# A change to a kernel

A Trainium2 kernel in Tile for eight cores. Each change is traced through the code before it is run; then its result is given, and at the end why.

## The inputs

From the reference program:

~~~python
kernel_name = 'mk_flamingo_gated_d1_seqx_r8_b3ad37'
~~~

The reference program's inputs, by name, type and shape, before any split over the cores:

~~~text
x: bfloat16 [4, 256, 256]
ctx_1024: bfloat16 [4, 256, 128]
g_xattn: bfloat16 [1]
g_ffn: bfloat16 [1]
L0_xattn_in_proj_w: bfloat16 [256, 128]
L0_xattn_conv_w: bfloat16 [256, 4]
L0_xattn_conv_b: bfloat16 [256]
L0_xattn_x_proj_w: bfloat16 [40, 256]
L0_xattn_dt_proj_w: bfloat16 [256, 8]
L0_xattn_dt_proj_b: bfloat16 [256]
L0_xattn_A_log: bfloat16 [256, 16]
L0_xattn_D: bfloat16 [256]
L0_ffn_gate_w: bfloat16 [8, 256]
L0_ffn_shared_wg: bfloat16 [352, 256]
L0_ffn_shared_wu: bfloat16 [352, 256]
L0_ffn_shared_wd: bfloat16 [256, 352]
L0_ffn_exp_wg: bfloat16 [8, 176, 256]
L0_ffn_exp_wu: bfloat16 [8, 176, 256]
L0_ffn_exp_wd: bfloat16 [8, 256, 176]
~~~

## The kernel

This version passes the check below.

~~~python
import numpy as np
import ml_dtypes
from concourse import mybir
from concourse.libnrt import (
    TRN2_NUM_CORES_PER_NODE,
    PhysicalAddress,
    get_dma_mask_from_physical,
    logical_to_physical_core_id,
)
from concourse.kernels.custom_comms.operand import DstId, remote_transfer
ACT = mybir.ActivationFunctionType
ALU = mybir.AluOpType
F32 = mybir.dt.float32
BF16 = mybir.dt.bfloat16
F32R = mybir.dt.float32r
POOL = mybir.EngineType.Pool
GROUPS = [list(range(8))]
ARMS = 4 * TRN2_NUM_CORES_PER_NODE
ALL = ("core_a", "core_b", "hbm")
BATCH = ("core_a", "core_b")
CUTS = ((0, 32), (32, 80), (80, 128))
FE, FS, FP = 176, 44, 224
FH = FP // 2
NE, NT = FE // 16, FP // 16
WG, WU, WD, WQ = 0, 1, 4 * NT, 6 * NT
WSLOT = 16 * WQ
FG = ((0, 4), (4, 8), (8, 11), (11, 14))
def input_shard_spec():
    return {
        "x": (BATCH, "hbm", None),
        "ctx_1024": (BATCH, None, None),
        "L0_xattn_dt_proj_w": ("hbm", None),
        "L0_xattn_dt_proj_b": ("hbm",),
        "L0_xattn_A_log": ("hbm", None),
            "L0_ffn_shared_wg": (ALL, None),
        "L0_ffn_shared_wu": (ALL, None),
        "L0_ffn_shared_wd": (ALL, None),
        "L0_ffn_exp_wg": (ALL, None, None),
        "L0_ffn_exp_wu": (ALL, None, None),
        "L0_ffn_exp_wd": (None, ALL, None),
    }
def _core(arm, rank):
    lg = arm.logical - arm.logical % 8 + rank
    return logical_to_physical_core_id(lg, arm.node_id_4 & 1, trn_type="TRN2")
def _engines(src, dst, n, taken=0):
    free = get_dma_mask_from_physical(src, dst) & ~taken
    mine = [e for e in range(16) if free >> e & 1][:n]
    assert len(mine) == n
    return sum(1 << e for e in mine)
def _send(arm, rank, engines, sem, src, dst):
    pa = PhysicalAddress.from_phys(_core(arm, rank))
    return remote_transfer(
        dst_ids=[DstId(rid=pa.rid, pnc=pa.pnc)],
        dma_engine_mask=engines,
        remote_sem=sem,
        src=src,
        dst=dst,
    )
def _constants():
    p = np.arange(128)
    m8 = (p[:, None] % 8 == np.arange(8)[None, :]).astype(np.float32)
    g16 = (p[:, None] // 8 == np.arange(16)[None, :]).astype(np.float32)
    return np.concatenate([m8, g16], axis=1).astype(ml_dtypes.bfloat16)
def kernel(tc, ins, outs):
    nc = tc.nc
    engines = {
        mybir.EngineType.PE,
        mybir.EngineType.Activation,
        mybir.EngineType.DVE,
        mybir.EngineType.Pool,
        mybir.EngineType.SP,
    }
    with tc.sbuf_pool(name="sb", bufs=1) as sb, tc.psum_pool(name="ps", bufs=1) as ps:
        with tc.manual_schedule(engines=engines):
            _kernel(tc, nc, ins, outs[0], sb, ps)
def _kernel(tc, nc, ins, out, sb, ps):
    x, ctx = ins["x"], ins["ctx_1024"]
    const_d = nc.inline_tensor(_constants(), name="kconst")
    def T(shape, dt, name, **k):
        return sb.tile(shape, dt, name=name, **k)
    def bank(tag, name, shape, dt=F32, bufs=None):
        return ps.tile(shape, dt, name=name, tag=tag, bufs=bufs)
    V, S, G, P = nc.vector, nc.scalar, nc.gpsimd, nc.tensor
    cw = T([128, 2, 4], BF16, "cw")
    win = T([128, 2, 128], BF16, "win")
    ctxn = T([128, 2, 128], BF16, "ctxn")
    xr = T([128, 256], BF16, "xr")
    xp = T([40, 256], BF16, "xp")
    dtw = T([128, 8], BF16, "dtw")
    cst = T([128, 24], BF16, "cst")
    sel = T([128, 16, 128], BF16, "sel")
    nw = [T([FH, 2, 256], BF16, f"nw{i}") for i in range(2)]
    nde = T([32, 8, FE], BF16, "nde")
    nds = T([32, 8, FP - FE], BF16, "nds")
    dmy = T([128, 256], BF16, "dmy")
    V.memset(dmy[:].bitcast(F32), 0.0)
    V.memset(nds[:, :, FS:], 0.0)
    for i in range(2):
        V.memset(nw[i][96:FH, 1, :].bitcast(F32), 0.0)
    alog = T([128, 16], BF16, "alog")
    gw = T([8, 256], BF16, "gw")
    cb = T([128, 2], BF16, "cb")
    dtb = T([128, 1], BF16, "dtb")
    gg = T([128, 2], BF16, "gg")
    dvec = T([128, 2], BF16, "dvec")
    nc.sync.dma_start(out=cw[:], in_=ins["L0_xattn_conv_w"].rearrange("(p a) k -> p a k", a=2))
    S.dma_start(out=win[:], in_=ins["L0_xattn_in_proj_w"].rearrange("(p a) d -> p a d", a=2))
    nc.sync.dma_start(out=ctxn[:], in_=ctx[0].rearrange("(p a) d -> p a d", a=2))
    nc.sync.dma_start(out=dtw[:], in_=ins["L0_xattn_dt_proj_w"][:, :])
    nc.sync.dma_start(out=xp[:], in_=ins["L0_xattn_x_proj_w"][:, :])
    for i, k in enumerate("gu"):
        we = ins[f"L0_ffn_exp_w{k}"][0]
        nc.sync.dma_start(out=nw[i][:, 0, :], in_=we[0:FH, :])
        nc.sync.dma_start(out=nw[i][0 : FE - FH, 1, :], in_=we[FH:FE, :])
        nc.sync.dma_start(out=nw[i][FE - FH : FE - FH + FS, 1, :], in_=ins[f"L0_ffn_shared_w{k}"][:, :])
        if not i:
            nc.sync.dma_start(out=xr[:], in_=x[0])
    nc.sync.dma_start(out=cst[:], in_=const_d[:, :])
    nc.sync.dma_start(out=nde[:], in_=ins["L0_ffn_exp_wd"].rearrange("r d f -> d r f"))
    nc.sync.dma_start(out=nds[:, :, 0:FS], in_=ins["L0_ffn_shared_wd"].rearrange("d (r f) -> d r f", r=8))
    nc.sync.dma_start(out=gw[:], in_=ins["L0_ffn_gate_w"][:, :])
    S.preload_act_table_set("silu_and_others")
    m8 = cst[:, 0:8]
    g16 = cst[:, 8:24]
    def warm(n, dst, first=True):
        for _ in range(n):
            P.matmul(dst, lhsT=dmy[:, 0:128], rhs=dmy[:, 0 : dst.shape[-1]], start=first, stop=first, skip_group_check=not first)
    ident = T([128, 128], BF16, "ident")
    G.memset(ident[:].bitcast(F32), 0.0)
    G.affine_select(
        out=ident[:], in_=ident[:], pattern=[[-1, 128]], compare_op=ALU.not_equal, fill=1.0, base=0, channel_multiplier=1
    )
    G.dma_start(out=cb[:], in_=ins["L0_xattn_conv_b"].rearrange("(p a) -> p a", a=2))
    G.dma_start(out=gg[:, 0:1], in_=ins["g_xattn"][:].partition_broadcast(128))
    G.dma_start(out=gg[:, 1:2], in_=ins["g_ffn"][:].partition_broadcast(128))
    G.dma_start(out=dtb[:], in_=ins["L0_xattn_dt_proj_b"].rearrange("(p o) -> p o", o=1))
    G.dma_start(out=alog[:], in_=ins["L0_xattn_A_log"][:, :])
    G.dma_start(out=dvec[:], in_=ins["L0_xattn_D"].rearrange("(p a) -> p a", a=2))
    ihb = T([128, 2, 128], BF16, "ihb")
    G.memset(ihb[:].bitcast(F32), 0.0)
    for arm in tc.SwitchCoreId([POOL], n=ARMS):
        h = arm.logical % 2
        for c in range(2):
            G.affine_select(
                out=ihb[:, c, :],
                in_=ihb[:, c, :],
                pattern=[[-1, 128]],
                compare_op=ALU.not_equal,
                fill=1.0,
                base=c - 128 * h,
                channel_multiplier=2,
            )
    ones = T([128, 1], F32, "ones")
    V.memset(ones[:], 1.0)
    nhalf = T([128, 1], F32, "nhalf")
    V.memset(nhalf[:], -0.5)
    epsc = T([128, 1], F32, "epsc")
    V.memset(epsc[:], 1e-5)
    ebase = T([128, 2], F32, "ebase")
    V.memset(ebase[:], float(np.exp(-1.0)))
    ebig = T([128, 16], F32, "ebig")
    V.memset(ebig[:], float(np.exp(1.0)))
    g16f = T([128, 16], F32, "g16f")
    io8 = T([128, 8], F32, "io8")
    dA = T([128, 16, 256], F32, "dA")
    V.memset(dA[:, :, 0:1], 0.0)
    mine = T([128, WSLOT], BF16, "mine")
    mq = mine[:].rearrange("p (i q) -> p i q", q=WQ)
    ctxT = T([128, 260], F32R, "ctxT")
    V.tensor_copy(out=ctxT[:, 0:4], in_=dmy[:, 0:4])
    every = T([128, 8, WSLOT], BF16, "every")
    yex = T([128, 2, 128], F32, "yex")
    fin = [T([hi - lo, 7, 256], BF16, f"fin{lo}") for lo, hi in CUTS]
    wb = bank("y", "wb", [128, 256])
    warm(10, wb[:])
    identf = T([128, 128], F32, "identf")
    V.tensor_copy(out=identf[:], in_=ident[:])
    centre = T([128, 2, 128], F32R, "centre")
    V.tensor_scalar(out=centre[:, 0, :], in0=ident[:], scalar1=-1.0 / 256, scalar2=None, op0=ALU.add)
    V.tensor_scalar(out=centre[:, 1, :], in0=ident[:], scalar1=0.0, scalar2=-1.0 / 256, op0=ALU.mult, op1=ALU.add)
    identr = T([128, 128], F32R, "identr")
    V.tensor_copy(out=identr[:], in_=ident[:])
    wdg = T([128, 2, 4, 128], BF16, "wdg")
    for c, lo, hi in ((0, 0, 2), (0, 2, 4), (1, 0, 4)):
        V.tensor_tensor(
            out=wdg[:, c, lo:hi],
            in0=ident[:].unsqueeze(1).to_broadcast([128, hi - lo, 128]),
            in1=cw[:, c, lo:hi].unsqueeze(2).to_broadcast([128, hi - lo, 128]),
            op=ALU.mult,
        )
    wT = T([128, 2, 512], F32R, "wT")
    ih = T([128, 2, 128], F32R, "ih")
    dD = T([128, 2, 128], F32R, "dD")
    ctp = bank("m", "ctp", [128, 256], BF16, 2)
    wps = [bank("a", f"wp{c}", [128, 512], bufs=2) for c in range(2)]
    for i in range(2):
        P.matmul(
            wps[0][:, 256 * i : 256 * i + 256],
            lhsT=win[:, 0, :],
            rhs=wdg[:, 0, 2 * i : 2 * i + 2].rearrange("p k e -> p (k e)"),
            start=True,
            stop=True,
        )
    for a in range(2):
        P.transpose(out=ctp[:, a * 128 : (a + 1) * 128], in_=ctxn[:, a, :], identity=ident[:])
    P.matmul(wps[1][:], lhsT=win[:, 1, :], rhs=wdg[:, 1].rearrange("p k e -> p (k e)"), start=True, stop=True)
    zst = T([128, 6], F32, "zst")
    zmv = T([128, 2], F32, "zmv")
    zrs = T([128, 1], F32, "zrs")
    znm = T([128, 1], F32, "znm")
    zmr = T([128, 1], F32, "zmr")
    zve = T([128, 1], F32, "zve")
    zd = T([128, 128], F32R, "zd")
    zs = T([128, 256], F32R, "zs")
    tg = T([128, 2], F32, "tg")
    u = T([128, 2, 256], F32R, "u")
    dtT = T([8, 128], BF16, "dtT")
    bcw = T([128, 2, 2, 16, 8], F32R, "bcw")
    w2 = T([128, 2, 128], F32R, "w2")
    xpe = xp[:].rearrange("r (p a) -> r a p", a=2)
    def conv(c):
        xc = bank("b", f"xc{c}", [128, 256], bufs=3)
        for k in range(4):
            P.matmul(xc[:], lhsT=wT[:, c, k * 128 : (k + 1) * 128], rhs=ctxT[:, 1 + k : 257 + k], start=k == 0, stop=k == 3)
        S.activation(out=u[:, c, :], in_=xc[:], func=ACT.Silu, bias=cb[:, c : c + 1])
    V.tensor_copy(
        out=ctxT[:, 4:260].rearrange("q (p a) -> q a p", a=2), in_=ctp[:].rearrange("q (a p) -> q a p", a=2)
    )
    for i in range(2):
        S.copy(out=wT[:, 0, 256 * i : 256 * i + 256], in_=wps[0][:, 256 * i : 256 * i + 256])
    for i in range(2):
        S.copy(out=wT[:, 1, 256 * i : 256 * i + 256], in_=wps[1][:, 256 * i : 256 * i + 256])
    S.activation(out=tg[:], in_=gg[:], func=ACT.Tanh)
    V.tensor_copy(out=ih[:], in_=ihb[:])
    conv(0)
    dtp = bank("m", "dtp", [8, 128], BF16, 2)
    P.transpose(out=dtp[:], in_=dtw[:], identity=ident[:])
    V.tensor_copy(out=dtT[:], in_=dtp[:])
    conv(1)
    S.preload_act_table_set("softplus")
    G.tensor_copy(
        out=sel[:].rearrange("e j (n i) -> e j n i", i=8),
        in_=ident[:].rearrange("e (j i) -> e j i", i=8).unsqueeze(2).to_broadcast([128, 16, 16, 8]),
    )
    w2p = bank("m", "w2p", [128, 2, 128], F32, 2)
    for c in range(2):
        P.matmul(w2p[:, c, :], lhsT=xpe[0:8, c, :], rhs=dtT[:], start=True, stop=True)
    xpt = bank("m", "xpt", [128, 2, 40], BF16, 2)
    for c in range(2):
        P.transpose(out=xpt[:, c, :], in_=xpe[:, c, :], identity=ident[0:40, 0:40])
    V.bn_stats(out=zst[:], in_=xr[:])
    V.tensor_scalar(out=zd[:], in0=identf[:], scalar1=tg[:, 0:1], scalar2=None, op0=ALU.mult)
    V.bn_aggr(out=zmv[:], in_=zst[:])
    V.tensor_copy(out=w2[:], in_=w2p[:])
    V.tensor_scalar(out=zve[:], in0=zmv[:, 1:2], scalar1=1e-5, scalar2=None, op0=ALU.add)
    dtf = T([128, 1], F32, "dtf")
    V.tensor_copy(out=dtf[:], in_=dtb[:])
    V.tensor_copy(out=g16f[:], in_=g16)
    for c in range(2):
        V.tensor_copy(
            out=bcw[:, c].rearrange("p w n i -> p (w n) i"), in_=xpt[:, c, 8:40].unsqueeze(2).to_broadcast([128, 32, 8])
        )
    wtps = []
    def turn(i):
        wtp = bank("a", f"wtp{i}", [128, 2, 2, FH], BF16, 2)
        wtps.append(wtp)
        for k in range(2):
            for a in range(2):
                P.transpose(out=wtp[:, k, a, :], in_=nw[i][:, a, k * 128 : (k + 1) * 128], identity=ident[0:FH, 0:FH])
    turn(0)
    def keep(i, copy):
        src = wtps[i][:].rearrange("p k a f -> p k (a f)")
        for o, n, lo, hi in ((2 * NE * i, NE, 0, FE), (4 * NE + 6 * i, 3, FE, FP)):
            copy(
                out=mq[:, :, o : o + 2 * n].rearrange("p i (k j) -> p k i j", k=2),
                in_=src[:, :, lo:hi].rearrange("p k (i j) -> p k i j", j=n),
            )
    aexp = T([128, 16], F32, "aexp")
    G.tensor_tensor(out=aexp[:], in0=ebig[:], in1=alog[:], op=ALU.pow)
    am = T([128, 16, 8], F32, "am")
    G.tensor_tensor(
        out=am[:],
        in0=aexp[:].unsqueeze(2).to_broadcast([128, 16, 8]),
        in1=m8.unsqueeze(1).to_broadcast([128, 16, 8]),
        op=ALU.mult,
    )
    dvf = T([128, 2], F32, "dvf")
    dp = bank("b", "dp", [128, 256], bufs=3)
    uo = bank("b", "uo", [128, 256], bufs=3)
    for c in range(2):
        P.matmul(dp[:], lhsT=w2[:, c, :], rhs=u[:, c, :], start=c == 0, stop=c == 1)
    for c in range(2):
        P.matmul(uo[:], lhsT=ih[:, c, :], rhs=u[:, c, :], start=c == 0, stop=c == 1)
    bcr = T([128, 2, 256], BF16, "bcr")
    bps = [bank("m", f"bp{w}", [128, 256], F32, 2) for w in range(2)]
    for w in range(2):
        for c in range(2):
            P.matmul(
                bps[w][:], lhsT=bcw[:, c, w].rearrange("p n i -> p (n i)"), rhs=u[:, c, :], start=c == 0, stop=c == 1
            )
    turn(1)
    arp = bank("y", "arp", [128, 16])
    P.matmul(arp[:], lhsT=am[:].rearrange("p n i -> p (n i)"), rhs=g16f[:], start=True, stop=True)
    uob = T([128, 256], BF16, "uob")
    delta = T([128, 256], BF16, "delta")
    arep = T([128, 16], F32, "arep")
    S.activation(out=delta[:], in_=dp[:], func=ACT.Softplus, bias=dtf[:])
    S.preload_act_table_set("exp_and_others")
    V.tensor_copy(out=uob[:], in_=uo[:])
    keep(0, V.tensor_copy)
    G.tensor_tensor(out=zrs[:], in0=zve[:], in1=nhalf[:], op=ALU.pow)
    G.tensor_tensor(out=znm[:], in0=zmv[:, 0:1], in1=zrs[:], op=ALU.mult)
    G.tensor_scalar(out=zmr[:], in0=znm[:], scalar1=-1.0, scalar2=None, op0=ALU.mult)
    G.tensor_copy(out=dvf[:], in_=dvec[:])
    for c in range(2):
        G.tensor_scalar(out=dD[:, c, :], in0=ihb[:, c, :], scalar1=dvf[:, c : c + 1], scalar2=None, op0=ALU.mult)
    du = T([128, 256], BF16, "du")
    V.tensor_tensor(out=du[:], in0=uob[:], in1=delta[:], op=ALU.mult)
    V.tensor_copy(out=bcr[:, 0, :], in_=bps[0][:])
    V.tensor_scalar(out=arep[:], in0=arp[:], scalar1=-1.0, scalar2=None, op0=ALU.mult)
    keep(1, V.tensor_copy)
    def gather_weights():
        with tc.collective(replica_groups=GROUPS, shared_outs=[every[:]], sems=1, stream="w") as cc:
            inc = cc.remote_dma_broadcast_einops(every[:], mine[:], remote_sem=cc.sems[0], repeat="R p f -> S p R f")
            cc.wait_inc(cc.sems[0], inc, acquire=[every[:]])
    dus = T([128, 16, 256], BF16, "dus")
    dbu = T([128, 16, 256], BF16, "dbu")
    hs = T([128, 16, 256], BF16, "hs")
    hc = T([128, 16, 256], BF16, "hc")
    groups = [[0], [1], [2]] + [[j, j + 1] for j in range(3, 15, 2)] + [[15]]
    NG = len(groups)
    on_dve = {0, 1}
    c_pool = {5, 6}
    drs, urs = {}, {}
    def js_of(g):
        return slice(groups[g][0], groups[g][-1] + 1)
    def flat(t, g):
        return t[:, js_of(g), :].rearrange("p j l -> p (j l)")
    def spread(tag, dst, src, g, bufs):
        dst[g] = bank(tag, f"{tag}r{g}", [128, len(groups[g]), 256], bufs=bufs)
        for i, j in enumerate(groups[g]):
            P.matmul(dst[g][:, i, :], lhsT=sel[:, j, :], rhs=src[:], start=True, stop=True)
    def drep(g):
        spread("a", drs, delta, g, 2)
    def urep(g):
        spread("b", urs, du, g, 3)
    def decay(g):
        for i, j in enumerate(groups[g]):
            S.activation(out=dA[:, j, 1:256], in_=drs[g][:, i, 1:256], func=ACT.Exp, scale=arep[:, j : j + 1])
    def bmul(g):
        brep = bcr[:, 0:1, :].to_broadcast([128, len(groups[g]), 256])
        if g in on_dve:
            V.tensor_tensor(out=dbu[:, js_of(g), :], in0=urs[g][:], in1=brep, op=ALU.mult)
        else:
            S.copy(out=dus[:, js_of(g), :], in_=urs[g][:])
            G.tensor_tensor(out=dbu[:, js_of(g), :], in0=dus[:, js_of(g), :], in1=brep, op=ALU.mult)
    def scan(g):
        V.tensor_tensor_scan(
            out=flat(hs, g), data0=flat(dA, g), data1=flat(dbu, g), initial=0.0, op0=ALU.mult, op1=ALU.add
        )
    def cmul(g):
        e = G if g in c_pool else V
        e.tensor_tensor(
            out=hc[:, js_of(g), :],
            in0=hs[:, js_of(g), :],
            in1=bcr[:, 1:2, :].to_broadcast([128, len(groups[g]), 256]),
            op=ALU.mult,
        )
    def ysum(g):
        for j in groups[g]:
            for t in range(2):
                P.matmul(
                    yT[:, t, 8 * j : 8 * j + 8],
                    lhsT=hc[:, j, t * 128 : (t + 1) * 128],
                    rhs=m8,
                    start=False,
                    stop=g == NG - 1,
                    skip_group_check=True,
                )
    zg = T([128, 256], F32, "zg")
    gT = T([128, 2, 8], F32R, "gT")
    gT0 = T([128, 2, 8], F32R, "gT0")
    tails = {g: [] for g in range(NG)}
    for g in (0, 1, 2, 3, 4, 5, 7, 8, 6):
        tails[min(g + 2 + 2 * (g in c_pool), NG - 1)].append(g)
    drep(0)
    decay(0)
    drep(1)
    decay(1)
    S.copy(out=bcr[:, 1, :], in_=bps[1][:])
    urep(0)
    urep(1)
    urep(2)
    bmul(0)
    bmul(1)
    bmul(2)
    for g in range(NG):
        if g + 2 < NG:
            drep(g + 2)
        if g + 3 < NG:
            urep(g + 3)
        if g:
            if g + 2 < NG:
                decay(g + 2)
            if g + 3 < NG:
                bmul(g + 3)
        else:
            bmul(3)
            decay(2)
        scan(g)
        if g == 1:
            wtd = bank("m", "wtd", [128, NT, 32], BF16, 2)
            for j in range(NT):
                src, n, o = (nde, NE, j) if j < NE else (nds, 3, j - NE)
                P.transpose(
                    out=wtd[:, j, :],
                    in_=src[:].rearrange("d r (i j) -> d (r i) j", j=n)[:, :, o],
                    identity=ident[0:32, 0:32],
                )
            S.copy(
                out=mq[:, :, WD:WQ].rearrange("p i (j e) -> p i j e", e=2),
                in_=wtd[:].rearrange("p j (i e) -> p i j e", e=2),
            )
        if g == 2:
            gather_weights()
        if g == 4:
            G.iota(io8[:], pattern=[[1, 8]], base=0, channel_multiplier=0, allow_small_or_imprecise_dtypes=True)
        if g == 3:
            gtp = bank("m", "gtp", [128, 2, 8], BF16, 2)
            for k in range(2):
                P.transpose(out=gtp[:, k, :], in_=gw[:, k * 128 : (k + 1) * 128], identity=ident[0:8, 0:8])
            S.copy(out=gT0[:], in_=gtp[:])
        if g == 5:
            gtc = bank("m", "gtc", [128, 2, 8], F32, 2)
            for k in range(2):
                for q in range(2):
                    P.matmul(
                        gtc[:, k, :],
                        lhsT=centre[:, 0 if q == k else 1, :],
                        rhs=gT0[:, q, :],
                        start=k == 0 and q == 0,
                        stop=k == 1 and q == 1,
                        skip_group_check=True,
                    )
        if g == 6:
            S.copy(out=gT[:], in_=gtc[:])
        if g == 7:
            S.preload_act_table_set("silu_and_others")
            S.activation(out=zs[:], in_=xr[:], func=ACT.Silu, scale=zrs[:], bias=zmr[:])
        if g and g - 1 not in c_pool:
            cmul(g - 1)
        if g - 1 in c_pool:
            cmul(g - 1)
        if g == 1:
            yT = bank("y", "yT", [128, 2, 128])
            for t in range(2):
                for c in range(2):
                    P.matmul(
                        yT[:, t, :],
                        lhsT=u[:, c, t * 128 : (t + 1) * 128],
                        rhs=dD[:, c, :],
                        start=t == 0 and c == 0,
                        stop=False,
                        skip_group_check=True,
                    )
        for q in tails[g]:
            if q == 8:
                ztp = bank("m", "ztp", [128, 256], F32, 2)
                for t in range(2):
                    ts = slice(t * 128, (t + 1) * 128)
                    P.matmul(ztp[:, ts], lhsT=zs[:, ts], rhs=zd[:], start=True, stop=True)
                S.copy(out=zg[:], in_=ztp[:])
            ysum(q)
        if 0 < g < NG - 1:
            warm(2 if g < 5 else 5 if g < 8 else 12, yT[:].rearrange("p t e -> p (t e)"), False)
    cmul(NG - 1)
    ysum(NG - 1)
    S.preload_act_table_set("abs_reciprocal_sqrt_and_small")
    yg = T([128, 2, 128], F32, "yg")
    V.tensor_tensor(out=yg[:], in0=yT[:], in1=zg[:].rearrange("p (t e) -> p t e", t=2), op=ALU.mult)
    wb2 = bank("a", "wb2", [128, 256], bufs=2)
    warm(16, wb2[:])
    with tc.collective(replica_groups=GROUPS, shared_outs=[yex[:]], sems=1, stream="y") as cc:
        for arm in tc.SwitchCoreId([POOL], n=ARMS):
            r = arm.logical % 8
            sends, taken = [], 0
            for t in range(2):
                m = _engines(arm.pa.phys, _core(arm, r - r % 2 + t), 8, taken)
                taken |= m
                sends.append(_send(arm, r - r % 2 + t, m, cc.sems[0].sem, yg[:, t, :], yex[:, r % 2, :]))
            cc.remote_dma_fused(sends)
        cc.wait_inc(cc.sems[0], 16, acquire=[yex[:]])
    for i in range(len(CUTS)):
        G.memset(fin[i][:].rearrange("p a b -> p (a b)").bitcast(F32), 0.0)
    x1r = T([128, 256], F32R, "x1r")
    x1 = x1r[:].bitcast(F32)
    V.tensor_tensor(out=x1r[:], in0=xr[:], in1=yex[:].rearrange("p a b -> p (a b)"), op=ALU.add)
    fst = T([128, 6], F32, "fst")
    fmv = T([128, 2], F32, "fmv")
    frs = T([128, 1], F32, "frs")
    V.bn_stats(out=fst[:], in_=x1)
    V.bn_aggr(out=fmv[:], in_=fst[:])
    xTr = T([128, 2, 128], F32R, "xTr")
    xcp = bank("m", "xcp", [128, 2, 128], F32, 2)
    for k in range(2):
        P.matmul(xcp[:, k, :], lhsT=x1r[:, k * 128 : (k + 1) * 128], rhs=identr[:], start=True, stop=True)
    warm(4, wb2[:])
    S.copy(out=xTr[:], in_=xcp[:])
    S.activation(out=frs[:], in_=fmv[:, 1:2], func=ACT.Abs_reciprocal_sqrt, bias=epsc[:])
    S.preload_act_table_set("silu_and_others")
    lg = bank("m", "lg", [128, 8], F32, 2)
    for k in range(2):
        P.matmul(lg[:], lhsT=xTr[:, k, :], rhs=gT[:, k, :], start=k == 0, stop=k == 1)
    xc1 = T([128, 256], F32R, "xc1")
    V.tensor_scalar(out=xc1[:], in0=x1, scalar1=fmv[:, 0:1], scalar2=None, op0=ALU.subtract)
    dr = T([128, 128], F32R, "dr")
    V.tensor_scalar(out=dr[:], in0=identf[:], scalar1=frs[:], scalar2=None, op0=ALU.mult)
    xT = T([128, 2, 128], BF16, "xT")
    xtps = [bank("b", f"xtp{k}", [128, 128], F32, 3) for k in range(2)]
    for k in range(2):
        P.matmul(xtps[k][:], lhsT=xc1[:, k * 128 : (k + 1) * 128], rhs=dr[:], start=True, stop=True)
    lgs = T([128, 8], F32, "lgs")
    top = T([128, 8], F32, "top")
    idx = T([128, 8], mybir.dt.uint32, "idx")
    V.tensor_scalar(out=lgs[:], in0=lg[:], scalar1=frs[:], scalar2=17.4, op0=ALU.mult, op1=ALU.min)
    V.max(out=top[:], in_=lgs[:])
    warm(3, wb2[:])
    V.tensor_copy(out=xT[:, 0, :], in_=xtps[0][:])
    V.max_index(out=idx[:], in_max=top[:], in_values=lgs[:])
    V.tensor_copy(out=xT[:, 1, :], in_=xtps[1][:])
    sg = T([128, NT, 128], BF16, "sg")
    hu = T([128, NT, 128], BF16, "hu")
    gps, ups = {}, {}
    ev = every[:].rearrange("p r (i q) -> p (r i) q", q=WQ)
    def half_up(c, o):
        lo, hi = FG[c]
        if o == WG:
            dst = gps[c] = bank("a", f"gp{c}", [128, hi - lo, 128], bufs=2)
        else:
            dst = ups[c] = bank("b", f"up{c}", [128, hi - lo, 128], bufs=3)
        order = [(k, j) for k in range(2) for j in range(lo, hi)] if (c, o) == (0, WG) else [
            (k, j) for j in range(lo, hi) for k in range(2)
        ]
        for n, (k, j) in enumerate(order):
            q = o * 2 * NE + k * NE + j if j < NE else 4 * NE + 6 * o + 3 * k + j - NE
            P.matmul(
                dst[:, j - lo, :],
                lhsT=ev[:, :, q],
                rhs=xT[:, k, :],
                start=n == 0,
                stop=n == len(order) - 1,
                skip_group_check=True,
            )
    def silu(c):
        lo, hi = FG[c]
        S.activation(out=sg[:, lo:hi, :], in_=gps[c][:], func=ACT.Silu)
    def hmul(c):
        lo, hi = FG[c]
        V.tensor_tensor(out=hu[:, lo:hi, :], in0=ups[c][:], in1=sg[:, lo:hi, :], op=ALU.mult)
    wrep = T([128, 128], BF16, "wrep")
    def wmul(c, e=V):
        lo, hi = FG[c]
        e.tensor_tensor(
            out=hu[:, lo:hi, :],
            in0=hu[:, lo:hi, :],
            in1=wrep[:].unsqueeze(1).to_broadcast([128, hi - lo, 128]),
            op=ALU.mult,
        )
    fo = bank("y", "fo", [128, 256])
    def down(c):
        lo, hi = FG[c]
        for j in range(lo, hi):
            P.matmul(
                fo[:],
                lhsT=hu[:, j, :],
                rhs=ev[:, :, WD + 2 * j : WD + 2 * j + 2],
                start=j == 0,
                stop=j == FG[2][1] - 1,
            )
    half_up(0, WG)
    half_up(0, WU)
    silu(0)
    half_up(1, WG)
    half_up(1, WU)
    silu(1)
    es = T([128, 2], F32, "es")
    G.tensor_tensor(out=es[:], in0=ebase[:], in1=top[:, 0:2], op=ALU.pow)
    idf = T([128, 2], F32, "idf")
    V.tensor_copy(out=idf[:], in_=idx[:, 0:2])
    hit = T([128, 2, 8], F32, "hit")
    sco = T([128, 2], F32, "sco")
    V.tensor_scalar(out=hit[:, 0, :], in0=io8[:], scalar1=idf[:, 0:1], scalar2=2.5, op0=ALU.is_equal, op1=ALU.mult)
    V.tensor_scalar(out=hit[:, 1, :], in0=io8[:], scalar1=idf[:, 1:2], scalar2=2.5, op0=ALU.is_equal, op1=ALU.mult)
    V.tensor_scalar(out=es[:], in0=es[:], scalar1=1.0, scalar2=None, op0=ALU.add)
    V.reciprocal(out=sco[:], in_=es[:])
    den = T([128, 1], F32, "den")
    rden = T([128, 1], F32, "rden")
    wt0 = T([128, 8], F32, "wt0")
    wt1 = T([128, 8], F32, "wt1")
    wt = T([128, 8, 16], BF16, "wt")
    V.tensor_scalar(out=den[:], in0=sco[:, 0:1], scalar1=sco[:, 1:2], scalar2=1e-20, op0=ALU.add, op1=ALU.add)
    V.tensor_scalar(out=wt0[:], in0=hit[:, 0, :], scalar1=sco[:, 0:1], scalar2=None, op0=ALU.mult)
    V.reciprocal(out=rden[:], in_=den[:])
    V.scalar_tensor_tensor(out=wt1[:], in0=hit[:, 1, :], scalar=sco[:, 1:2], in1=wt0[:], op0=ALU.mult, op1=ALU.add)
    V.tensor_scalar(
        out=wt[:], in0=wt1[:].unsqueeze(2).to_broadcast([128, 8, 16]), scalar1=rden[:], scalar2=None, op0=ALU.mult
    )
    hmul(0)
    wr = bank("m", "wr", [128, 128], F32, 2)
    P.matmul(wr[:], lhsT=wt[:].rearrange("p e i -> p (e i)"), rhs=ident[:], start=True, stop=True)
    S.copy(out=wrep[:], in_=wr[:])
    half_up(2, WG)
    half_up(2, WU)
    half_up(3, WG)
    half_up(3, WU)
    silu(2)
    silu(3)
    hmul(1)
    wmul(0, G)
    wmul(1)
    hmul(2)
    hmul(3)
    wmul(2)
    down(0)
    down(1)
    down(3)
    down(2)
    res = T([128, 256], BF16, "res")
    V.scalar_tensor_tensor(out=res[:], in0=fo[:], scalar=tg[:, 1:2], in1=x1, op0=ALU.mult, op1=ALU.add)
    rows = out[:, :, :].flatten_outer_dims()
    nc.sync.dma_start(out=rows[0:128, :], in_=res[:])
    with tc.collective(replica_groups=GROUPS, shared_outs=[f[:] for f in fin], sems=len(CUTS), stream="z") as cc:
        for arm in tc.SwitchCoreId([POOL], n=ARMS):
            r = arm.logical % 8
            if r == 0:
                cc.wait_entry_barrier(synchronizes=[f[:] for f in fin])
                for i, (lo, hi) in enumerate(CUTS):
                    cc.wait_inc(cc.sems[i], 56, acquire=[fin[i][:]])
            else:
                m = _engines(arm.pa.phys, _core(arm, 0), 8)
                for i, (lo, hi) in enumerate(CUTS):
                    src = res[lo:hi, :]
                    cc.remote_dma_fused([_send(arm, 0, m, cc.sems[i].sem, src, fin[i][:, r - 1, :])])
    for i, (lo, hi) in enumerate(CUTS):
        nc.sync.dma_start(out=rows[128:1024, :].rearrange("(r p) d -> p r d", p=128)[lo:hi], in_=fin[i][:])
~~~

## The check

Each version is built for the chip and then run in the instruction-level simulator with its race detector on. The run must end, and the outputs must be finite and agree with the reference within bounds. A version can fail by a data race, a semaphore race, a deadlock, NaN or inf, wrong values, a read of memory that it has not written, or a refusal by the build. The simulator fills memory that was never written with NaN and refuses most reads of bytes that still belong to an earlier tile. Tile gives a tile its slot at its first write; tiles of one tag take their slots in the order in which the code first writes them, while other ready work may be reordered; a deadlock over slots is found when the kernel is built.

## Change 1, to the kernel above

~~~diff
--- before.py
+++ after.py
@@ -131,10 +131,10 @@
         out=ident[:], in_=ident[:], pattern=[[-1, 128]], compare_op=ALU.not_equal, fill=1.0, base=0, channel_multiplier=1
     )
     G.dma_start(out=cb[:], in_=ins["L0_xattn_conv_b"].rearrange("(p a) -> p a", a=2))
+    G.dma_start(out=alog[:], in_=ins["L0_xattn_A_log"][:, :])
     G.dma_start(out=gg[:, 0:1], in_=ins["g_xattn"][:].partition_broadcast(128))
     G.dma_start(out=gg[:, 1:2], in_=ins["g_ffn"][:].partition_broadcast(128))
     G.dma_start(out=dtb[:], in_=ins["L0_xattn_dt_proj_b"].rearrange("(p o) -> p o", o=1))
-    G.dma_start(out=alog[:], in_=ins["L0_xattn_A_log"][:, :])
     G.dma_start(out=dvec[:], in_=ins["L0_xattn_D"].rearrange("(p a) -> p a", a=2))
     ihb = T([128, 2, 128], BF16, "ihb")
     G.memset(ihb[:].bitcast(F32), 0.0)
@@ -180,6 +180,10 @@
     V.tensor_scalar(out=centre[:, 1, :], in0=ident[:], scalar1=0.0, scalar2=-1.0 / 256, op0=ALU.mult, op1=ALU.add)
     identr = T([128, 128], F32R, "identr")
     V.tensor_copy(out=identr[:], in_=ident[:])
+    V.tensor_copy(
+        out=sel[:, 0:8].rearrange("e j (n i) -> e j n i", i=8),
+        in_=ident[:, 0:64].rearrange("e (j i) -> e j i", i=8).unsqueeze(2).to_broadcast([128, 8, 16, 8]),
+    )
     wdg = T([128, 2, 4, 128], BF16, "wdg")
     for c, lo, hi in ((0, 0, 2), (0, 2, 4), (1, 0, 4)):
         V.tensor_tensor(
@@ -231,6 +235,10 @@
     for i in range(2):
         S.copy(out=wT[:, 1, 256 * i : 256 * i + 256], in_=wps[1][:, 256 * i : 256 * i + 256])
     S.activation(out=tg[:], in_=gg[:], func=ACT.Tanh)
+    V.tensor_copy(
+        out=sel[:, 8:16].rearrange("e j (n i) -> e j n i", i=8),
+        in_=ident[:, 64:128].rearrange("e (j i) -> e j i", i=8).unsqueeze(2).to_broadcast([128, 8, 16, 8]),
+    )
     V.tensor_copy(out=ih[:], in_=ihb[:])
     conv(0)
     dtp = bank("m", "dtp", [8, 128], BF16, 2)
@@ -238,10 +246,6 @@
     V.tensor_copy(out=dtT[:], in_=dtp[:])
     conv(1)
     S.preload_act_table_set("softplus")
-    G.tensor_copy(
-        out=sel[:].rearrange("e j (n i) -> e j n i", i=8),
-        in_=ident[:].rearrange("e (j i) -> e j i", i=8).unsqueeze(2).to_broadcast([128, 16, 16, 8]),
-    )
     w2p = bank("m", "w2p", [128, 2, 128], F32, 2)
     for c in range(2):
         P.matmul(w2p[:, c, :], lhsT=xpe[0:8, c, :], rhs=dtT[:], start=True, stop=True)
@@ -255,7 +259,6 @@
     V.tensor_scalar(out=zve[:], in0=zmv[:, 1:2], scalar1=1e-5, scalar2=None, op0=ALU.add)
     dtf = T([128, 1], F32, "dtf")
     V.tensor_copy(out=dtf[:], in_=dtb[:])
-    V.tensor_copy(out=g16f[:], in_=g16)
     for c in range(2):
         V.tensor_copy(
             out=bcw[:, c].rearrange("p w n i -> p (w n) i"), in_=xpt[:, c, 8:40].unsqueeze(2).to_broadcast([128, 32, 8])
@@ -299,8 +302,6 @@
                 bps[w][:], lhsT=bcw[:, c, w].rearrange("p n i -> p (n i)"), rhs=u[:, c, :], start=c == 0, stop=c == 1
             )
     turn(1)
-    arp = bank("y", "arp", [128, 16])
-    P.matmul(arp[:], lhsT=am[:].rearrange("p n i -> p (n i)"), rhs=g16f[:], start=True, stop=True)
     uob = T([128, 256], BF16, "uob")
     delta = T([128, 256], BF16, "delta")
     arep = T([128, 16], F32, "arep")
@@ -308,9 +309,9 @@
     S.preload_act_table_set("exp_and_others")
     V.tensor_copy(out=uob[:], in_=uo[:])
     keep(0, V.tensor_copy)
-    G.tensor_tensor(out=zrs[:], in0=zve[:], in1=nhalf[:], op=ALU.pow)
-    G.tensor_tensor(out=znm[:], in0=zmv[:, 0:1], in1=zrs[:], op=ALU.mult)
-    G.tensor_scalar(out=zmr[:], in0=znm[:], scalar1=-1.0, scalar2=None, op0=ALU.mult)
+    V.tensor_copy(out=g16f[:], in_=g16)
+    arp = bank("y", "arp", [128, 16])
+    P.matmul(arp[:], lhsT=am[:].rearrange("p n i -> p (n i)"), rhs=g16f[:], start=True, stop=True)
     G.tensor_copy(out=dvf[:], in_=dvec[:])
     for c in range(2):
         G.tensor_scalar(out=dD[:, c, :], in0=ihb[:, c, :], scalar1=dvf[:, c : c + 1], scalar2=None, op0=ALU.mult)
@@ -329,7 +330,7 @@
     hc = T([128, 16, 256], BF16, "hc")
     groups = [[0], [1], [2]] + [[j, j + 1] for j in range(3, 15, 2)] + [[15]]
     NG = len(groups)
-    on_dve = {0, 1}
+    on_dve = {0, 1, 2}
     c_pool = {5, 6}
     drs, urs = {}, {}
     def js_of(g):
@@ -387,13 +388,11 @@
     decay(0)
     drep(1)
     decay(1)
-    S.copy(out=bcr[:, 1, :], in_=bps[1][:])
     urep(0)
     urep(1)
     urep(2)
     bmul(0)
     bmul(1)
-    bmul(2)
     for g in range(NG):
         if g + 2 < NG:
             drep(g + 2)
@@ -407,6 +406,7 @@
         else:
             bmul(3)
             decay(2)
+            S.copy(out=bcr[:, 1, :], in_=bps[1][:])
         scan(g)
         if g == 1:
             wtd = bank("m", "wtd", [128, NT, 32], BF16, 2)
@@ -424,6 +424,9 @@
         if g == 2:
             gather_weights()
         if g == 4:
+            G.tensor_tensor(out=zrs[:], in0=zve[:], in1=nhalf[:], op=ALU.pow)
+            G.tensor_tensor(out=znm[:], in0=zmv[:, 0:1], in1=zrs[:], op=ALU.mult)
+            G.tensor_scalar(out=zmr[:], in0=znm[:], scalar1=-1.0, scalar2=None, op0=ALU.mult)
             G.iota(io8[:], pattern=[[1, 8]], base=0, channel_multiplier=0, allow_small_or_imprecise_dtypes=True)
         if g == 3:
             gtp = bank("m", "gtp", [128, 2, 8], BF16, 2)
@@ -447,7 +450,11 @@
         if g == 7:
             S.preload_act_table_set("silu_and_others")
             S.activation(out=zs[:], in_=xr[:], func=ACT.Silu, scale=zrs[:], bias=zmr[:])
-        if g and g - 1 not in c_pool:
+        if g == 1:
+            bmul(2)
+        if g == 2:
+            cmul(0)
+        if g > 1 and g - 1 not in c_pool:
             cmul(g - 1)
         if g - 1 in c_pool:
             cmul(g - 1)
~~~

### Trace

1. The hunks in order.
 - The `alog` DMA moves up two places on the Pool queue, with the same tile and source.
 - A vector copy fills `sel[:, 0:8]` after `identr`, and a second fills `sel[:, 8:16]` after `tg`. The single Pool copy of all of `sel` goes.
 - `g16f` and the `arp` matmul (tag "y") move below `keep(0, V.tensor_copy)`.
 - The `zrs`, `znm`, `zmr` chain on Pool moves into the loop at g == 4.
 - `on_dve` gains 2, and `bmul(2)` moves from before the loop into g == 1.
 - `S.copy(out=bcr[:, 1, :], ...)` moves into g == 0, after `decay(2)`.
 - `cmul(0)` moves from g == 1 to g == 2, and the general condition becomes `g > 1`.

2. `alog`. Its first reader is `aexp` on Pool, traced far below. The tile is separate from `gg`, `dtb` and `cb`, so only queue positions change. Closed.

3. `sel`: do the halves hold the same values as before? The old copy gave sel[e, j, n, i] = ident[e, 8j+i] for j in 0..15. First half: the output `[128, 8, 128]` is viewed as [128, 8, 16, 8]. The input `ident[:, 0:64]` becomes [128, 8, 8], then [128, 8, 1, 8], broadcast to [128, 8, 16, 8]. For j = 0 it reads columns 0..7, and for j = 7 columns 56..63. Second half: `ident[:, 64:128]`, where local j = 0 is columns 64..71 (global j = 8) and local j = 7 is columns 120..127 (j = 15). All 16 rows of `sel` are written, none twice. Both operands are SBUF bf16 starting at partition 0, which the vector engine may copy.

4. Who reads `sel` first? `spread` does, at `lhsT=sel[:, j, :]`, first in `drep(0)`, traced after both copies. `ident` is written by the Pool `affine_select` before either copy, and `identf` on the same vector queue already needs it. Could the second copy stall something? It sits between the `ctxT` copy and `ih`, and its only input is `ident`, so it cannot block on later work.

5. `g16f` and `arp`. Tensor-queue order was `turn(1)`, `arp`, `drep(0)`. Nothing on that queue lies between the old and new `arp` places, so it is unchanged. The vector queue now runs `uob`, `keep(0)`, `g16f`, `du`, `bcr[:, 0, :]`, `arep`. Is there a cycle? `arp` needs `g16f`, which follows `keep(0)`, which needs `turn(0)`, issued on the tensor queue before `arp`. `uob` needs `uo`, also earlier. `du` needs `delta` from the scalar engine, which needs `dp` and `dtf`, both earlier. `arep` reads `arp` after that, and `decay(0)` needs `arep`. `drep(0)` reuses a tag "a" slot from `wtp0`, released by `keep(0)`. The chain is acyclic. Tag "y" still passes through `wb`, `arp`, `yT`, and `arp` is read by `arep` before `yT` is first written at g == 1.

6. The `zrs` chain. Are any of the three read before g == 4? The printed readers are `znm` and `zmr` inside the chain and `zs` at g == 7 through `scale=zrs[:], bias=zmr[:]`. `frs` is a different tile. `zve`, `zmv` and `nhalf` are written by the vector engine long before. Each Pool step reads and writes the same 128 partitions, so every Q7 core stays on its own 16. The write at g == 4 precedes the read at g == 7, and Tile supplies that wait.

7. Slots of tag "b" (3 buffers) with the late `bmul(2)`. Order of first writes: xc0, xc1, dp, uo, urs0, urs1, urs2, urs3, urs4, urs5.
 - g = 0: `urep(3)` needs urs0 released, which `bmul(0)` on the vector queue before the loop does.
 - g = 1: `urep(4)` needs urs1, released by `bmul(1)`, also before the loop.
 - g = 2: `urep(5)` needs a free slot: that of urs3, released by the scalar copy of `bmul(3)` at g = 0, or that of urs2, released by the `bmul(2)` traced in g = 1 after `scan(1)`.

8. Can that last wait close a cycle? The vector queue runs bmul0, bmul1, scan0, scan1, bmul2, scan2, cmul0, cmul1. Bmul2 needs urs2, written on the tensor queue before the loop, and `bcr[:, 0, :]`. Scan1 needs dA for j = 1 from `decay(1)` and dbu from bmul1. None of these waits on urep(5). `scan(2)` reads `flat(dbu, 2)`, written by bmul2 just ahead of it, and dA from `decay(2)` at g = 0. Its first column is the zero memset. `dus[:, 2]` is no longer written, and no line reads it, since `bmul` takes the `on_dve` branch for 2.

9. Legality of bmul2: one PSUM input (`urs[2]`, fp32) and one SBUF bf16 broadcast, with output to SBUF. The Trainium skill's PSUM page allows the vector engine one tensor input from PSUM per instruction, and this has one.

10. `bcr[:, 1, :]`. The scalar queue at g = 0 is the bmul(3) copy, decay(2), then this copy. Its readers are the `cmul` calls, the first now `cmul(0)` at g = 2, traced later. `bps[1]` is held longer. Tag "m" goes bp0 slot 0, bp1 slot 1, wtd slot 0, gtp slot 1. `wtd` at g = 1 needs only bp0, read by the vector copy. `gtp` at g = 3 needs bp1, released at g = 0. If dependencies on `bcr` cover the whole tile, this write also waits for bmul(3) on Pool, which needs an earlier scalar copy and the earlier vector copy into `bcr[:, 0, :]`, so no loop forms.

11. The cmul/ysum counts. There are 3 + 6 + 1 groups, NG = 10. At g = 1 the condition fails and 0 is not in `c_pool`, so nothing is emitted. At g = 2, cmul(0) then cmul(1); g = 3 gives cmul(2); g = 6 and 7 give groups 5 and 6 on Pool; g = 9 gives cmul(8), and cmul(9) follows the loop. Each group occurs once. `tails[2]` holds 0, so `ysum(0)` runs at g = 2 after cmul(0). `tails[3]` holds 1.

12. The weight gather at g = 2 still needs `mine`: `keep(0)`, `keep(1)` and the scalar copy into `mq[:, :, WD:WQ]` at g = 1. That copy stands behind bmul(4)'s scalar copy, which needs urs4, which needs bmul1. Pool ahead of the gather has bmul(3), bmul(4), bmul(5). Bmul(5) needs urs5, whose slot comes from bmul(3)'s scalar copy or from bmul2, and the inputs of both are independent of the gather. So Pool reaches the gather.

13. Weighing: the riskiest new access is the late `bmul(2)`, which holds a tag "b" slot across two further first writes. It closes because `bmul(2)` is issued in g = 1 while `urep(5)`, the first that could take that slot, is issued in g = 2. No value, order or operand rule was found broken, so the forecast is a pass.

Verdict before the run: it passes the check (chance of passing: 92 in 100).

### Result

The version passed the check.

## Why change 1 passed

A near version read memory that it had not written, or went out of bounds:

~~~text
concourse.bass_interp.WorkerFailure: Worker process crashed during simulation: 1 (exit code 1), 2 (exit code 1), 3 (exit code 1), 4 (exit code 1), 5 (exit code 1), 6 (exit code 1), 7 (exit code 1), 8 (exit code 1)
Worker 1 raised RuntimeError: Attempt to read data for sbuf tensor g16f_3238 (id: 32) accessed memory that's uninitialized
(The other workers' errors are in this exception's `raised`, and on stderr.)
~~~

From that version to this one:

~~~diff
--- before.py
+++ after.py
@@ -303,6 +303,4 @@
             )
     turn(1)
-    arp = bank("y", "arp", [128, 16])
-    P.matmul(arp[:], lhsT=am[:].rearrange("p n i -> p (n i)"), rhs=g16f[:], start=True, stop=True)
     uob = T([128, 256], BF16, "uob")
     delta = T([128, 256], BF16, "delta")
@@ -313,4 +311,6 @@
     keep(0, V.tensor_copy)
     V.tensor_copy(out=g16f[:], in_=g16)
+    arp = bank("y", "arp", [128, 16])
+    P.matmul(arp[:], lhsT=am[:].rearrange("p n i -> p (n i)"), rhs=g16f[:], start=True, stop=True)
     G.tensor_copy(out=dvf[:], in_=dvec[:])
     for c in range(2):
~~~

The riskiest spot is `g16f`. Change 1 moves `V.tensor_copy(out=g16f[:], in_=g16)` from before the `bcw` copies to after `keep(0, V.tensor_copy)`, and the only reader of `g16f` is the `arp` matmul, `rhs=g16f[:]`.

Tile derives its semaphores from accesses in the order in which the code traces them, so a read traced before any write has no producer to wait for. The near version kept the matmul right after `turn(1)`, ahead of the moved copy. Its worker 1 stopped with "Attempt to read data for sbuf tensor g16f_3238 ... uninitialized", which names the tile; the matmul is its only reader. In this version `arp = bank("y", "arp", [128, 16])` and its matmul follow the copy, so the read waits for the vector write.

The deciding rule comes from the code's order together with the message. The other moves keep writer before reader too: both `sel` halves precede `drep(0)`, `zrs` and `zmr` at g == 4 precede `zs` at g == 7, `bcr[:, 1, :]` at g == 0 precedes `cmul(0)` at g == 2, and `bmul(2)` follows `scan(1)` but precedes `scan(2)` and `urep(5)`.

On a chip. No chip run of this version is shown, and a pass in the simulator leaves that open.

The trace in hindsight. The forecast was right. Step 5 decided it, though it argued mostly about cycles: its vector queue order puts `g16f` ahead of `arep`, and "`arp` needs `g16f`" is the dependency that the near version broke. It did not say outright that the write must be traced before the read, and step 13 ranked the `bmul(2)` slot as riskiest instead. The pass settles the slot doubts for tags "a", "b", "m" and "y" in this build and the simulator only.

One count is false. Step 1 says that the `alog` DMA "moves up two places on the Pool queue"; it moves up three, past the two `gg` DMAs and the `dtb` DMA. The verdict does not turn on it, since these DMAs write separate tiles and `alog` is still written before `aexp` reads it.

To carry over. When a change moves the only write of a tile later in a Tile kernel, find every reader of that tile and check that each is still traced after the write; a reader left above it has no producer to wait for.
